# A change to a kernel

A Trainium2 kernel in raw Bass for eight cores. Each change is traced through the code before it is run; then its result is given, and at the end why.

## The inputs

From the reference program:

~~~python
kernel_name = 'mk_seq_preln_d1_jaxref_2048_64ff3f'
~~~

The reference program's inputs, by name, type and shape, before any split over the cores:

~~~text
L0_attn_x: float32 [2, 4096, 2048]
L0_attn_Wqkv: float32 [2048, 6144]
L0_attn_bqkv: float32 [6144]
L0_attn_Wout: float32 [2048, 2048]
L0_attn_bout: float32 [2048]
L0_attn_slopes: float32 [16]
L0_ffn_w_gate: float32 [2048, 8]
L0_ffn_wi_0: float32 [8, 2048, 1024]
L0_ffn_wi_1: float32 [8, 2048, 1024]
L0_ffn_wo: float32 [8, 1024, 2048]
~~~

## The kernel

This version passes the check below. Parts that the changes do not touch are left out, as marked.

~~~python
import contextlib
import numpy as np
import ml_dtypes
import concourse.bass as bass
import concourse.mybir as mybir
from concourse.bass_utils import run_bass_kernel_spmd
F32 = mybir.dt.float32
BF16 = mybir.dt.bfloat16
U32 = mybir.dt.uint32
AF = mybir.ActivationFunctionType
ALU = mybir.AluOpType
P = 128
NT = 8
NPT = 24
NTT = NPT + NT
H = 16
NPAIR = 8
C = 2048
NCH = 16
NE = 8
M = 1024
NHC = 8
KB = 1024
KiB = 1024
NB = 23
NW = 5
NW2 = 4
NCONV = (NE - 1) * NW * 2
BIG = 20000
NMT = 4
NYB = 3
NCR = 8 + 8 + 64 + 64 + NB + NB + 1 + 1 + 1 + NW
def build_program():
    nc = bass.Bass("TRN2", target_bir_lowering=False)
    stack = contextlib.ExitStack()
    def dram(name, shape, dtype, kind):
        return nc.dram_tensor(name, shape, dtype, kind=kind).ap()
    d_x = dram("xs", [KB, C], F32, "ExternalInput")
    d_xp = dram("xp", [NPT * P, C], F32, "ExternalInput")
    d_wkv = dram("wkv_im", [NPAIR, P, NCH * 512], F32, "ExternalInput")
    d_wq = dram("wq_im", [NPAIR, P, NCH * 256], F32, "ExternalInput")
    d_bkv = dram("bkv_im", [NPAIR, 512], F32, "ExternalInput")
    d_bq = dram("bq_im", [P, H], F32, "ExternalInput")
# ... lines 44 to 48 left out
    d_sq = dram("c_sq", [P, 4 * P], BF16, "ExternalInput")
    d_pts = dram("c_pts", [P, 2 * (NPT + 1)], F32, "ExternalInput")
# ... lines 51 to 57 left out
    d_meta = dram("metad", [NE * KB + NB * P, NMT], F32, "Internal")
    d_wb = dram("wbd", [(NE - 1) * NW * P, 4 * C], BF16, "Internal")
    d_aT = dram("aTd", [NPAIR, P, 2 * KB], BF16, "Internal")
    B = 18 * KiB
    def at(name, shape, dtype, off):
        return nc.alloc_sbuf_tensor_at(name, shape, dtype, offset=B + off)
    s_xT = at("s_xT", [P, NTT * C], BF16, 0)
    s_wkv = at("s_wkv", [P, 2 * NCH * 512], BF16, 128 * KiB)
# ... lines 66 to 71 left out
    s_wgf = at("s_wgf", [P, NCH * NE], F32, 160 * KiB)
    o = 176 * KiB
    def nxt(name, shape, dtype):
        nonlocal o
        h = at(name, shape, dtype, o)
        o += (int(np.prod(shape[1:])) * (2 if dtype == BF16 else 4) + 31) // 32 * 32
        return h
    s_qT = nxt("s_qT", [P, 2 * KB], BF16)
    s_qdT = nxt("s_qdT", [P, 2 * KB], BF16)
    s_sq = nxt("s_sq", [P, 4 * P], BF16)
# ... lines 82 to 86 left out
    s_bq = nxt("s_bq", [P, H], F32)
    s_slo = nxt("s_slo", [P, H], F32)
    s_negs = nxt("s_negs", [P, H], F32)
    s_dcoef = nxt("s_dcoef", [P, H], F32)
    s_pts = nxt("s_pts", [P, 2 * (NPT + 1)], F32)
    s_rs = nxt("s_rs", [P, (NPT + 1) * H], F32)
    NKV = 6
    o_kv = o
    s_kv = nxt("s_kv", [P, NKV * 512], BF16)
    NKP = 4
# ... lines 97 to 101 left out
    s_wg = nxt("s_wg", [P, NCH * NE], BF16)
# ... lines 103 to 120 left out
    def nxr(name, shape, dtype):
        nonlocal r
        h = at(name, shape, dtype, r)
        r += (int(np.prod(shape[1:])) * (2 if dtype == BF16 else 4) + 31) // 32 * 32
        return h
    s_lgt = nxr("s_lgt", [P, NE], F32)
    s_max8 = nxr("s_max8", [P, NE], F32)
    s_idx8 = nxr("s_idx8", [P, NE], U32)
    s_idxf = nxr("s_idxf", [P, 2], F32)
    s_dx = nxr("s_dx", [P, 1], F32)
    s_den = nxr("s_den", [P, 1], F32)
    s_oh = nxr("s_oh", [P, 2 * NE], F32)
    s_ohs = nxr("s_ohs", [P, NE], BF16)
    s_rk = nxr("s_rk", [P, NE], F32)
    s_ohr = nxr("s_ohr", [P, 2 * NE], F32)
    s_pos = nxr("s_pos", [P, 2 * 2], U32)
    s_posf = nxr("s_posf", [P, 2], F32)
    s_meta = nxr("s_meta", [P, 2 * 2 * NMT], F32)
    s_sec = nxr("s_sec", [P, 1], F32)
    s_tok = nxr("s_tok", [P, 2], F32)
    s_carry = nxr("s_carry", [P, NE], F32)
    s_cnt = nxr("s_cnt", [P, NE], F32)
    assert r <= o_bkv + 2 * KiB, r - o_bkv
    s_wo = at("s_wo", [P, 4 * 2 * C], BF16, 0)
    s_xg = at("s_xg", [P, 3 * C], BF16, 32 * KiB)
    s_xgT = at("s_xgT", [P, 2 * C], BF16, 44 * KiB)
    s_silu = at("s_silu", [P, 2 * KB], BF16, 52 * KiB)
# ... lines 148 to 172 left out
    def rtcols(n):
        nonlocal q
        q += n
        return s_rt[:, q - n:q]
    c_iota8, c_e1024, c_thr, c_pre = rtcols(8), rtcols(8), rtcols(64), rtcols(64)
    c_b, c_bp, c_p, c_pw, c_pw2, c_w128 = rtcols(NB), rtcols(NB), rtcols(1), rtcols(1), rtcols(1), rtcols(NW)
    def xr(tt):
        return (s_xr0, s_xr1, s_xr2)[tt % 3]
    def xn(tt):
        return s_xn1 if tt % 2 else s_xn0
    def staged(c):
        return s_st1 if c else s_st0
    def piece(c):
        if c < 4:
            return s_wi[:, c * 4 * C:(c + 1) * 4 * C]
        if c < NW:
            return s_wo[:, 0:4 * C]
        return s_wo[:, (c - 1) * C:c * C]
    def wcount(b, c):
        return 16 * (b + 2) if c < NW else 16 * (b + 1)
    c_ident = s_sq[:, 0:P]
    c_diff = s_sq[:, P:2 * P]
    c_tri = s_sq[:, 2 * P:3 * P]
    c_iota = s_sq[:, 3 * P:4 * P]
    pbs = [stack.enter_context(nc.psum_tensor(f"pb{i}", [P, 512], F32)) for i in range(8)]
    def pbank(i, n=512):
        return pbs[i].ap()[:, 0:n]
    def pbankb(i, n):
        return pbs[i].ap().bitcast(BF16)[:, 0:n]
    def sem(name):
        return stack.enter_context(nc.semaphore(name))
    def semn(name, n=2):
        return [sem(name + str(i)) for i in range(n)]
    d_const, d_wkvl, d_wql, d_bkvl = sem("d_const"), semn("d_wkvl"), sem("d_wql"), sem("d_bkvl")
    d_xl, d_aTo, d_aTl, d_wo2l = semn("d_xl", 3), sem("d_aTo"), sem("d_aTl"), semn("d_wo2l", 16)
    d_boutl, d_xrl, d_x1o, d_xno = sem("d_boutl"), semn("d_xrl", 3), semn("d_x1o", 3), semn("d_xno")
    d_init, d_initp, d_rtl, d_cv, d_ms = sem("d_init"), sem("d_initp"), sem("d_rtl"), semn("d_cv"), semn("d_ms")
    d_mt, d_xg, d_w, d_sc = semn("d_mt", 4), semn("d_xg", 3), semn("d_w", NW + NW2), [semn("d_s" + k, NYB) for k in "ab"]
    a_neg, a_con, a_dec, a_qrow, a_std, a_ln, a_te = (sem(n) for n in ("a_neg", "a_con", "a_dec", "a_qrow", "a_std", "a_ln", "a_te"))
    a_kp, a_kt, a_o, a_q = sem("a_kp"), sem("a_kt"), sem("a_o"), sem("a_q")
    a_dx, a_xt, a_sl, a_y = sem("a_dx"), sem("a_xt"), sem("a_sl"), sem("a_y")
    v_own, v_set, v_rs, v_dec = sem("v_own"), sem("v_set"), sem("v_rs"), sem("v_dec")
    v_agg, v_nmr, v_te, v_kv, v_s, v_sbf = (sem(n) for n in ("v_agg", "v_nmr", "v_te", "v_kv", "v_s", "v_sbf"))
    v_scm, v_qd, v_res, v_mx, v_oh, v_pos = (sem(n) for n in ("v_scm", "v_qd", "v_res", "v_mx", "v_oh", "v_pos"))
    v_pr, v_cp = sem("v_pr"), semn("v_cp")
    v_midx, v_widx, v_xt, v_in, v_it, v_y = (sem(n) for n in ("v_midx", "v_widx", "v_xt", "v_in", "v_it", "v_y"))
    p_tp, p_kv, p_su, p_q, p_kt, p_sc, p_o = (sem(n) for n in ("p_tp", "p_kv", "p_su", "p_q", "p_kt", "p_sc", "p_o"))
    p_op, p_g, p_rk = sem("p_op"), sem("p_g"), sem("p_rk")
    p_xt, p_f1, p_it, p_f2 = sem("p_xt"), sem("p_f1"), sem("p_it"), sem("p_f2")
    g_xb = sem("g_xb")
    def xbuf(n):
        return n % 3 if n <= 26 else (n - 27) % 2
    def xprev(n):
        before = [m for m in range(n) if xbuf(m) == xbuf(n)]
        return before[-1] if before else None
    def xuse(n):
        return len([m for m in range(n + 1) if xbuf(m) == xbuf(n)])
    def xtile(n):
        b = xbuf(n)
        return s_xi2[:, :] if b == 2 else s_xi01[:, b * C:(b + 1) * C]
    def xhat(n):
        return s_xh1 if n % 2 else s_xh0
    def tbank(n):
        if n >= 28:
            return 7, 2
        return (4, 5) if n % 2 else (6, 7)
    def units(p):
        if p == 0:
            seq = []
            for t in range(NTT):
                seq.append(("kv", t))
                if t == 25:
                    seq += [("q", 0), ("q", 1)]
                if t == 29:
                    seq += [("q", 2), ("q", 3)]
            return seq
        return [("q", g) for g in range(4)] + [("kv", t) for t in range(NTT)]
    def slots_after(p, unit):
        kind, i = unit
        if kind == "kv":
            return [(p, i - NPT)] if i >= NPT else []
        return [(p - 1, 8 + i)] if p >= 1 else []
    QBANK = (7, 2, 7, 2)
    def kvstep(p, t):
        return NTT * p + t
    def su(p, t):
        return 31 * p + t
    def kvsl(s, a, b):
        base = (s % NKV) * 512
        return s_kv[:, base + a:base + b]
    def kpsl(m, hh):
        base = (m % NKP) * 256 + hh * P
        return s_kp[:, base:base + P]
    def in_slot(j, lag):
        c = j - lag
        return c if 0 <= c < NT else None
    OPBANK = ((0, 1), (3, 7))
    def sync_program(sp):
        def load_x(n):
            if xprev(n) is not None:
                sp.wait_ge(a_ln, xprev(n) + 1)
            src = d_xp[n * P:(n + 1) * P, :] if n < NPT else d_x[(n - NPT) * P:(n - NPT + 1) * P, :]
            sp.dma_start(out=xtile(n), in_=src).then_inc(d_xl[xbuf(n)], 16)
        load_x(0)
        for dst, src in ((s_sq[:], d_sq), (s_pts[:], d_pts), (s_bq[:], d_bq),
                         (s_slo[:], d_slopes.partition_broadcast(P)), (s_wgf[:], d_wg)):
            sp.dma_start(out=dst, in_=src).then_inc(d_const, 16)
        sp.dma_start(out=s_bkv[:], in_=d_bkv[0:1, :].partition_broadcast(P)).then_inc(d_bkvl, 16)
        for n in range(1, NTT):
            load_x(n)
        sp.dma_start(out=d_y[KB:KB + P, :], in_=d_zero).then_inc(d_init, 16)
        sp.dma_start(out=d_meta, in_=d_minit).then_inc(d_init, 16)
        for p in range(1, NPAIR):
            sp.wait_ge(v_kv, NTT * p)
            sp.dma_start(out=s_bkv[:], in_=d_bkv[p:p + 1, :].partition_broadcast(P)).then_inc(d_bkvl, 16)
            sp.wait_ge(a_o, NT * p)
            sp.dma_start(out=d_aT[p - 1], in_=s_aT[:]).then_inc(d_aTo, 16)
        sp.wait_ge(p_q, 4 * NPAIR)
        sp.dma_start(out=s_bout[:], in_=d_bout.partition_broadcast(P)).then_inc(d_boutl, 16)
        for p in range(NPAIR - 1):
            sp.wait_ge(d_aTo, 16 * (NPAIR - 1))
            sp.wait_ge(p_kv, kvstep(NPAIR - 1, 16 + p) + 1)
            sp.dma_start(out=s_aTr[:, p * 2 * KB:(p + 1) * 2 * KB], in_=d_aT[p]).then_inc(d_aTl, 16)
        def load_xr(tt):
            sp.dma_start(out=xr(tt)[:, :], in_=d_x[tt * P:(tt + 1) * P, :]).then_inc(d_xrl[tt % 3], 16)
        sp.wait_ge(p_kv, NTT * NPAIR)
        load_xr(0)
        load_xr(2)
        sp.wait_ge(v_kv, NTT * NPAIR)
        sp.dma_start(out=s_rt[:], in_=d_rt).then_inc(d_rtl, 16)
        sp.wait_ge(v_scm, NT * NPAIR)
        sp.dma_start(out=s_tri2[:], in_=d_tri).then_inc(d_rtl, 16)
        sp.wait_ge(p_o, NT * NPAIR)
        load_xr(1)
        for tt in range(NT):
            if 1 <= tt <= NT - 3:
                sp.wait_ge(d_x1o[(tt - 1) % 3], 16 * ((tt - 1) // 3 + 1))
                load_xr(tt + 2)
            rows = slice(tt * P, (tt + 1) * P)
            sp.wait_ge(v_res, 2 * (tt + 1))
            sp.dma_start(out=d_y[rows, :], in_=xr(tt)[:, :]).then_inc(d_x1o[tt % 3], 16)
            sp.wait_ge(a_ln, NTT + tt + 1)
            sp.dma_start(out=d_xn[rows, :], in_=xn(tt)[:, :]).then_inc(d_xno[tt % 2], 16)
    def pool_program(po):
        def load_wkv(p):
            if p == 1:
                po.wait_ge(a_ln, NTT)
            elif p >= 2:
                po.wait_ge(p_kv, NTT * (p - 1))
            for hf in range(2):
                dst = s_wkv[:, (p % 2) * 8192 + hf * 4096:(p % 2) * 8192 + (hf + 1) * 4096]
                po.dma_start(out=dst, in_=d_wkv[p, :, hf * 4096:(hf + 1) * 4096]).then_inc(d_wkvl[hf], 16)
        def load_wq(p):
            if p == 0:
                po.wait_ge(v_set, 2)
            else:
                po.wait_ge(p_q, 4 * p)
            po.dma_start(out=s_wq[:], in_=d_wq[p]).then_inc(d_wql, 16)
        def convert(i):
            if i >= 2:
                po.wait_ge(d_cv[i % 2], 16 * (i // 2))
            g, cs = i // 2, slice(i % 2 * 2 * C, (i % 2 + 1) * 2 * C)
            po.dma_start(out=d_wb[g * P:(g + 1) * P, cs], in_=d_wffn[(NW + g) * P:(NW + g + 1) * P, cs]).then_inc(d_cv[i % 2], 16)
        load_wkv(0)
        load_wq(0)
        po.dma_start(out=d_xn[KB:KB + P, :], in_=d_zero).then_inc(d_initp, 16)
        for i in range(6):
            po.wait_ge(a_ln, 8 + 4 * i)
            convert(i)
        load_wkv(1)
        for p in range(1, NPAIR):
            load_wq(p)
            if p >= 2:
                for i in range(11 * p - 16, min(11 * p - 5, NCONV)):
                    convert(i)
            if p + 1 < NPAIR:
                load_wkv(p + 1)
        for h in range(H):
            po.wait_ge(p_kv, kvstep(NPAIR - 1, h) + 1)
            po.dma_start(out=s_wo2[:, h * C:(h + 1) * C], in_=d_wout[h * P:(h + 1) * P, :]).then_inc(d_wo2l[h], 16)
        po.wait_ge(p_kv, NTT * NPAIR)
        def load_first(c):
            if c < NW:
                for hf in range(2):
                    cs = slice(hf * 2 * C, (hf + 1) * 2 * C)
                    po.dma_start(out=piece(c)[:, cs], in_=d_wffn[c * P:(c + 1) * P, cs]).then_inc(d_w[c], 16)
            else:
                po.dma_start(out=piece(c), in_=d_wo32[(c - NW) * P:(c - NW + 1) * P, :]).then_inc(d_w[c], 16)
        def scatter_meta(tt):
            par = tt % 2
            po.wait_ge(v_pos, tt + 1)
            for k in range(2):
                po.indirect_dma_start(
                    d_meta, bass.IndirectOffsetOnAxis(ap=s_pos[:, 2 * par + k:2 * par + k + 1], axis=0),
                    s_meta[:, NMT * (2 * par + k):NMT * (2 * par + k + 1)], None).then_inc(d_ms[par], 16)
        def add_bout(tt):
            po.wait_ge(d_xrl[tt % 3], 16 * (tt // 3 + 1))
            po.tensor_tensor(xr(tt)[:, :], xr(tt)[:, :], s_bout[:], ALU.add).then_inc(g_xb, 1)
        for c in range(3):
            load_first(c)
        po.wait_ge(d_boutl, 16)
        po.wait_ge(d_init, 32)
        po.wait_ge(d_initp, 16)
        for tt in range(NT):
# ... lines 377 to 381 left out
        po.wait_ge(d_x1o[0], 48)
        po.wait_ge(a_ln, NTT + 7)
        load_first(3)
        scatter_meta(NT - 2)
        scatter_meta(NT - 1)
        def gather_meta(b):
            po.indirect_dma_start(s_mt[:, NMT * b:NMT * (b + 1)], None, d_meta,
                                  bass.IndirectOffsetOnAxis(ap=s_midx[:, b:b + 1], axis=0)).then_inc(d_mt[b % 4], 16)
        def tokens(b, col=0):
            return bass.IndirectOffsetOnAxis(ap=s_mt[:].bitcast(U32)[:, NMT * b + col:NMT * b + col + 1], axis=0)
        def gather_x(b):
            po.wait_ge(d_mt[b % 4], 16 * (b // 4 + 1))
            if b >= 3:
                po.wait_ge(p_xt, 2 * (b - 2))
            po.indirect_dma_start(s_xg[:, (b % 3) * C:(b % 3 + 1) * C], None, d_xn, tokens(b),
                                  bounds_check=last_tok if b >= 3 else last_x, oob_is_err=False).then_inc(d_xg[b % 3], 16)
        def gather_w2(b, i):
            po.indirect_dma_start(piece(NW + i), None, d_wo32,
                                  bass.IndirectOffsetOnAxis(ap=s_widx2[:, b * NW2 + i:b * NW2 + i + 1], axis=0),
                                  bounds_check=last_row2, oob_is_err=False).then_inc(d_w[NW + i], 16)
        def gather_staged(b, c):
            if b == 1:
                po.wait_ge(v_pr, c + 1)
            else:
                po.wait_ge(v_cp[c], b - 1)
            gather_w(b, c)
        def gather_w(b, c):
            dst = staged(c)[:] if c < 2 else piece(c)
            po.indirect_dma_start(dst, None, d_wb,
                                  bass.IndirectOffsetOnAxis(ap=s_widx[:, b * NW + c:b * NW + c + 1], axis=0),
                                  bounds_check=last_row, oob_is_err=False).then_inc(d_w[c], 16)
        def scatter_y(b, second):
            if second:
                if b >= 1:
                    po.wait_ge(d_sc[0][(b - 1) % NYB], 16 * ((b - 1) // NYB + 1))
            else:
                po.wait_ge(a_y, 2 * (b + 1))
                po.wait_ge(v_y, 2 * (b + 1))
            po.indirect_dma_start(d_y, tokens(b, 2 + second), s_yb[:, (b % NYB) * C:(b % NYB + 1) * C], None,
                                  compute_op=ALU.add, bounds_check=last_tok, oob_is_err=False).then_inc(d_sc[second][b % NYB], 16)
        last_tok, last_x = po.to_reg(KB - 1), po.to_reg(KB + P - 1)
        po.wait_ge(v_midx, 1)
        po.wait_ge(d_ms[0], 16 * NT)
        po.wait_ge(d_ms[1], 16 * NT)
        for b in range(4):
            gather_meta(b)
        po.wait_ge(d_xno[0], 64)
        po.wait_ge(d_xno[1], 64)
        gather_x(0)
        gather_x(1)
        po.wait_ge(p_op, 2 * NT)
        for c in range(4, NW + NW2):
            load_first(c)
        last_row = po.to_reg((NE - 1) * NW * P - 1)
        last_row2 = po.to_reg(NE * NW2 * P - 1)
        po.wait_ge(v_widx, 2)
        for par in range(2):
            po.wait_ge(d_cv[par], 16 * NCONV // 2)
        po.wait_ge(d_x1o[0], 48)
        po.wait_ge(d_x1o[1], 48)
        po.wait_ge(d_x1o[2], 32)
        for b in range(NB):
            if b == 0:
                gather_staged(1, 0)
                gather_staged(1, 1)
            if b + 2 < NB:
                gather_x(b + 2)
            if b + 4 < NB:
                gather_meta(b + 4)
            if b + 2 < NB:
                gather_staged(b + 2, 0)
                gather_staged(b + 2, 1)
            if b + 1 < NB:
                for c in range(2, 4):
                    po.wait_ge(p_f1, 8 * b + 2 * c + 2)
                    gather_w(b + 1, c)
            if b >= 1:
                po.wait_ge(p_f2, 8 * (b - 1) + 4)
                gather_w(b, 4)
                for i in range(NW2):
                    po.wait_ge(p_f2, 8 * (b - 1) + 5 + i)
                    gather_w2(b, i)
                scatter_y(b - 1, 0)
                scatter_y(b - 1, 1)
        scatter_y(NB - 1, 0)
        scatter_y(NB - 1, 1)
        for b in range(NB - NYB, NB):
            po.wait_ge(d_sc[0][b % NYB], 16 * (b // NYB + 1))
            po.wait_ge(d_sc[1][b % NYB], 16 * (b // NYB + 1))
    def scalar_program(act):
        act.wait_ge(v_set, 3)
        for t in range(NPT + 1):
            act.activation(s_rs[:, t * H:(t + 1) * H], s_negs[:], AF.Exp, scale=s_pts[:, t:t + 1]).then_inc(a_con, 1)
        act.activation(s_dcoef[:], s_negs[:], AF.Exp, scale=float(P)).then_inc(a_con, 1)
        def exp_qrow(p):
            for hh in range(2):
                act.activation(s_qrow[:, hh * P:(hh + 1) * P], c_iota, AF.Exp,
                               scale=s_negs[:, 2 * p + hh:2 * p + hh + 1]).then_inc(a_qrow, 1)
        def exp_decay(p):
            if p >= 1:
                act.wait_ge(v_scm, NT * p)
            for hh in range(2):
                act.activation(s_dec[:, hh * P:(hh + 1) * P], c_diff, AF.Exp,
                               scale=s_negs[:, 2 * p + hh:2 * p + hh + 1]).then_inc(a_dec, 1)
        exp_qrow(0)
        exp_decay(0)
        def std(n, par):
            act.wait_ge(v_agg, n + 1)
            act.activation(s_rstd[:, par:par + 1], s_aggr[:, 2 * par + 1:2 * par + 2], AF.Sqrt, bias=s_eps[:]).then_inc(a_std, 1)
        def apply(n, src, dst, par):
            act.wait_ge(v_nmr, n + 1)
            if n >= 2:
                act.wait_ge(p_tp, 2 * (n - 1))
            act.activation(dst, src, AF.Identity, bias=s_nmr[:, par:par + 1], scale=s_rstd[:, par:par + 1]).then_inc(a_ln, 1)
        def evict_t(n):
            act.wait_ge(p_tp, 2 * n + 1)
            act.copy(s_xT[:, n * C:n * C + KB], pbankb(tbank(n)[0], KB)).then_inc(a_te, 1)
        def first_norm(n):
            apply(n, xtile(n), xhat(n)[:, :], n % 2)
        def kprime(p, t):
            s, m = kvstep(p, t), su(p, t)
            act.wait_ge(v_kv, s + 1)
            if p == 0 and t == 0:
                act.wait_ge(v_rs, 1)
            if m >= NKP:
                act.wait_ge(p_su, m - NKP + 1)
            col = min(t, NPT) * H + 2 * p
            act.activation(kpsl(m, 0), kvsl(s, 0, P), AF.Identity, scale=s_rs[:, col:col + 1])
            act.activation(kpsl(m, 1), kvsl(s, P, 2 * P), AF.Identity, scale=s_rs[:, col + 1:col + 2]).then_inc(a_kp, 1)
        def slot(p, j):
            c = in_slot(j, 2)
# ... lines 513 to 519 left out
            if c is not None:
                k = NT * p + c
                act.wait_ge(p_o, k + 1)
                if p == 0 and c == 0:
                    act.wait_ge(p_tp, 2 * NTT)
                if p >= 1 and c == 0:
                    act.wait_ge(d_aTo, 16 * p)
                dst = s_aT[:].rearrange("p (h t) -> p h t", h=2)[:, :, c * P:(c + 1) * P]
                act.copy(dst, pbank(6, 256).rearrange("p (h t) -> p h t", h=2)).then_inc(a_o, 1)
        def evict_q(p, g):
            q = 4 * p + g
            half, hh = g // 2, g % 2
            act.wait_ge(p_q, q + 1)
            if p >= 1:
                act.wait_ge(p_sc, NT * (p - 1) + 4 * (half + 1))
            dst = s_qT[:, hh * KB + half * 512:hh * KB + (half + 1) * 512]
            act.activation(dst, pbank(QBANK[g]), AF.Identity, bias=s_bq[:, 2 * p + hh:2 * p + hh + 1]).then_inc(a_q, 1)
        std(0, 0)
        first_norm(0)
        std(1, 1)
        first_norm(1)
        evict_t(0)
        std(2, 0)
        first_norm(2)
        evict_t(1)
        std(3, 1)
        for p in range(NPAIR):
            for unit in units(p):
                kind, i = unit
                if kind == "kv":
                    if p == 0:
                        if i + 2 < NTT:
                            evict_t(i + 2)
                        if i + 3 < NTT:
                            first_norm(i + 3)
# ... lines 555 to 571 left out
        def evict_t2(tt):
            n = NTT + tt
            act.wait_ge(p_tp, 2 * n + 1)
            act.copy(s_x2T[:, (tt % 2) * C:(tt % 2) * C + KB], pbankb(4, KB)).then_inc(a_te, 1)
        def gate_exp(tt):
            act.wait_ge(v_mx, tt + 1)
            act.activation(s_dx[:], s_max8[:, 0:1], AF.Exp, bias=s_max8[:, 1:2], scale=-1.0).then_inc(a_dx, 1)
        for tt in range(NT):
            n, par = NTT + tt, tt % 2
# ... lines 581 to 583 left out
            if tt >= 2:
                act.wait_ge(d_xno[par], 16 * (tt // 2))
            apply(n, xr(tt)[:, :], xn(tt)[:, :], par)
            if tt >= 1:
# ... lines 588 to 590 left out
        def evict_x(b):
            act.wait_ge(p_xt, 2 * b + 1)
            act.copy(s_xgT[:, (b % 2) * C:(b % 2) * C + KB], pbankb(6, KB)).then_inc(a_xt, 1)
        def silu(b):
            par = b % 2
            act.wait_ge(p_f1, 8 * (b + 1))
            if b >= 2:
                act.wait_ge(v_in, 2 * (b - 1))
            for i in range(2):
                act.activation(s_silu[:, par * KB + i * 512:par * KB + (i + 1) * 512], pbank(i), AF.Silu).then_inc(a_sl, 1)
        def evict_y(b, half):
            act.wait_ge(p_f2, 8 * b + 4 * half + 4)
            if half == 0 and b >= NYB:
                act.wait_ge(d_sc[0][b % NYB], 16 * (b // NYB))
                act.wait_ge(d_sc[1][b % NYB], 16 * (b // NYB))
            y0 = (b % NYB) * C + half * KB
            act.activation(s_yb[:, y0:y0 + 512], pbank(4), AF.Copy, scale=s_mt[:, NMT * b + 1:NMT * b + 2]).then_inc(a_y, 1)
        evict_x(0)
        for b in range(NB):
# ... lines 610 to 616 left out
        evict_y(NB - 1, 0)
        evict_y(NB - 1, 1)
    def vector_program(ve):
        own = 0
        def then_own(inst):
            nonlocal own
            own += 1
            inst.then_inc(v_own, 1)
        ve.memset(s_eps[:], 1e-5).then_inc(v_set, 1)
        ve.wait_ge(d_const, 5 * 16)
        ve.tensor_copy(s_wg[:], s_wgf[:]).then_inc(v_set, 1)
        ve.tensor_scalar(s_negs[:], s_slo[:], -1.0, None, ALU.mult).then_inc(v_set, 1)
        def stats(n, xsl, par):
            stt = s_stat[:, par * 24:par * 24 + 24]
            for q in range(4):
                then_own(ve.bn_stats(stt[:, 6 * q:6 * q + 6], xsl[:, 512 * q:512 * (q + 1)]))
            ve.wait_ge(v_own, own)
            if n >= 2:
                ve.wait_ge(a_ln, n - 1)
            ve.bn_aggr(s_aggr[:, par * 2:par * 2 + 2], stt).then_inc(v_agg, 1)
        def scales(n, par):
            rst = s_rstd[:, par:par + 1]
            ve.wait_ge(a_std, n + 1)
            then_own(ve.reciprocal(rst, rst))
            ve.wait_ge(v_own, own)
            ve.tensor_scalar(s_nmr[:, par:par + 1], s_aggr[:, 2 * par:2 * par + 1], rst, -1.0, ALU.mult, ALU.mult).then_inc(v_nmr, 1)
        def first_stats(n):
            ve.wait_ge(d_xl[xbuf(n)], 16 * xuse(n))
            stats(n, xtile(n), n % 2)
        def evict_t(n):
            ve.wait_ge(p_tp, 2 * n + 2)
            ve.tensor_copy(s_xT[:, n * C + KB:(n + 1) * C], pbankb(tbank(n)[1], KB)).then_inc(v_te, 1)
        def evict_kv(p, t):
            s = kvstep(p, t)
            ve.wait_ge(p_kv, s + 1)
            if t == 0:
                ve.wait_ge(d_bkvl, 16 * (p + 1))
            u = s - NKV
            if u >= 0:
# ... lines 656 to 661 left out
        def mask_decay(p):
            ve.wait_ge(a_dec, 2 * (p + 1))
            ve.tensor_tensor(s_dec[:].rearrange("p (h t) -> p h t", h=2), s_dec[:].rearrange("p (h t) -> p h t", h=2),
                             c_tri.unsqueeze(1).broadcast_to([P, 2, P]), ALU.mult).then_inc(v_dec, 1)
        def first_state(p):
            k = NT * p
            ve.wait_ge(p_su, su(p, NPT))
            if p >= 1:
                ve.wait_ge(v_sbf, k)
                ve.wait_ge(p_o, k - 3)
            ve.tensor_copy(s_S[:], pbank(2, 256)).then_inc(v_s, 1)
            ve.tensor_copy(s_Sbf[:, (k % 4) * 256:(k % 4 + 1) * 256], pbank(2, 256)).then_inc(v_sbf, 1)
        def slot(p, j):
# ... lines 675 to 691 left out
            if c is not None:
# ... lines 693 to 696 left out
                if k >= 2:
                    ve.wait_ge(p_o, k - 1)
                ve.tensor_tensor(s_scm[:, (k % 2) * 256:(k % 2 + 1) * 256], pbank(5, 256), s_dec[:], ALU.mult).then_inc(v_scm, 1)
        def evict_q(p, g):
            q = 4 * p + g
            half, hh = g // 2, g % 2
            ve.wait_ge(a_q, q + 1)
            if g == 0:
                ve.wait_ge(a_qrow, 2 * (p + 1))
            if p >= 1:
                ve.wait_ge(p_o, NT * (p - 1) + 4 * (half + 1))
            dst = s_qdT[:, hh * KB + half * 512:hh * KB + (half + 1) * 512]
            row = s_qrow[:, hh * P:(hh + 1) * P].unsqueeze(1).broadcast_to([P, 4, P])
            ve.scalar_tensor_tensor(dst.rearrange("p (c t) -> p c t", c=4), pbank(QBANK[g]).rearrange("p (c t) -> p c t", c=4),
                                    s_bq[:, 2 * p + hh:2 * p + hh + 1], row, ALU.add, ALU.mult).then_inc(v_qd, 1)
        first_stats(0)
        scales(0, 0)
        first_stats(1)
        scales(1, 1)
        first_stats(2)
        scales(2, 0)
        evict_t(0)
        first_stats(3)
        scales(3, 1)
        evict_t(1)
        ve.wait_ge(a_con, NPT + 2)
        rs3 = s_rs[:].rearrange("p (t h) -> p t h", h=H)
        mask = s_pts[:, NPT + 1:].unsqueeze(2).broadcast_to([P, NPT + 1, H])
        ve.tensor_tensor(rs3, rs3, mask, ALU.mult).then_inc(v_rs, 1)
        mask_decay(0)
        for p in range(NPAIR):
            for unit in units(p):
                kind, i = unit
                if kind == "kv":
                    if p == 0:
                        if i + 2 < NTT:
                            evict_t(i + 2)
                        if i + 4 < NTT:
                            first_stats(i + 4)
# ... lines 736 to 753 left out
        def residual(tt, half):
            ve.wait_ge(p_op, 2 * tt + half + 1)
            if half == 0:
                ve.wait_ge(g_xb, tt + 1)
            for b in range(2):
                cs = slice(half * KB + b * 512, half * KB + (b + 1) * 512)
                res = ve.tensor_tensor(xr(tt)[:, cs], pbank(OPBANK[half][b]), xr(tt)[:, cs], ALU.add)
            res.then_inc(v_res, 1)
        def evict_t2(tt):
            n = NTT + tt
            ve.wait_ge(p_tp, 2 * n + 2)
            ve.tensor_copy(s_x2T[:, (tt % 2) * C + KB:(tt % 2 + 1) * C], pbankb(5, KB)).then_inc(v_te, 1)
        def chain(inst):
            then_own(inst)
            ve.wait_ge(v_own, own)
        oh3 = s_oh[:].rearrange("p (k e) -> p k e", k=2)
        ohr3 = s_ohr[:].rearrange("p (k e) -> p k e", k=2)
        def top2(tt):
            par = tt % 2
            ve.wait_ge(p_g, tt + 1)
            chain(ve.tensor_copy(s_lgt[:], pbank(6, NE)))
            if tt >= 1:
                ve.wait_ge(a_dx, tt)
            ve.max(s_max8[:], s_lgt[:]).then_inc(v_mx, 1)
            ve.wait_ge(v_mx, tt + 1)
            chain(ve.max_index(s_idx8[:], s_max8[:], s_lgt[:]))
            chain(ve.tensor_copy(s_idxf[:], s_idx8[:, 0:2]))
            if tt == 0:
                ve.wait_ge(d_rtl, 32)
                then_own(ve.tensor_copy(s_carry[:], c_e1024))
            then_own(ve.tensor_scalar(s_sec[:], s_idxf[:, 0:1], s_idxf[:, 1:2], float(BIG), ALU.is_gt, ALU.mult))
            for k in range(2):
                then_own(ve.tensor_scalar(oh3[:, k, :], c_iota8, s_idxf[:, k:k + 1], None, ALU.is_equal))
            ve.wait_ge(v_own, own)
            ve.tensor_tensor(s_ohs[:], oh3[:, 0, :], oh3[:, 1, :], ALU.add).then_inc(v_oh, 1)
            ve.wait_ge(a_dx, tt + 1)
            chain(ve.tensor_scalar(s_den[:], s_dx[:], 1.0, None, ALU.add))
            if tt >= 2:
                ve.wait_ge(d_ms[par], 32 * (tt // 2))
            m0 = 2 * NMT * par
            w1, w2 = s_meta[:, m0 + 1:m0 + 2], s_meta[:, m0 + NMT + 1:m0 + NMT + 2]
            chain(ve.reciprocal(w1, s_den[:]))
            then_own(ve.tensor_mul(w2, s_dx[:], w1))
            mu = s_meta[:].bitcast(U32)
            chain(ve.tensor_scalar(s_tok[:, 0:1], c_p, s_sec[:], float(tt * P), ALU.add, ALU.add))
            then_own(ve.tensor_scalar(s_tok[:, 1:2], c_p, s_sec[:], float(BIG + tt * P), ALU.subtract, ALU.add))
            for k in range(2):
                then_own(ve.tensor_scalar(mu[:, m0 + NMT * k:m0 + NMT * k + 1], c_p, float(tt * P), None, ALU.add))
            ve.wait_ge(v_own, own)
            then_own(ve.tensor_copy(mu[:, m0 + 2:m0 + 4], s_tok[:]))
            for k in range(2):
                then_own(ve.tensor_copy(mu[:, m0 + NMT + 2 + k:m0 + NMT + 3 + k], s_tok[:, 1 - k:2 - k]))
            ve.wait_ge(p_rk, tt + 1)
            chain(ve.tensor_tensor(s_rk[:], pbank(2)[:, 0:NE], s_carry[:], ALU.add))
            then_own(ve.tensor_tensor(s_carry[:], pbank(2)[:, NE:2 * NE], s_carry[:], ALU.add))
            chain(ve.tensor_tensor(ohr3, oh3, s_rk[:].unsqueeze(1).broadcast_to([P, 2, NE]), ALU.mult))
            chain(ve.tensor_reduce(s_posf[:], ohr3, mybir.AxisListType.X, ALU.add))
            ve.tensor_copy(s_pos[:, 2 * par:2 * par + 2], s_posf[:]).then_inc(v_pos, 1)
        for tt in range(NT):
            n, par = NTT + tt, tt % 2
            residual(tt, 0)
            if tt >= 2:
                top2(tt - 2)
            residual(tt, 1)
            ve.wait_ge(v_res, 2 * (tt + 1))
            stats(n, xr(tt), par)
            scales(n, par)
            if tt >= 1:
                evict_t2(tt - 1)
# ... lines 823 to 829 left out
        AX = mybir.AxisListType.X
# ... lines 831 to 843 left out
        chain(ve.scalar_tensor_tensor(s_row[:], s_eb[:, 1:NB + 1], float(KB), c_bp, ALU.mult, ALU.add))
        ve.scalar_tensor_tensor(s_midx[:], s_off[:], -float(P), s_row[:], ALU.mult, ALU.add).then_inc(v_midx, 1)
        then_own(ve.tensor_tensor(s_chg[:], s_eb[:, 1:NB + 1], s_eb[:, 0:NB], ALU.is_gt))
        chain(ve.tensor_scalar(s_wr[:], s_eb[:, 1:NB + 1], float(NW * P), c_pw, ALU.mult, ALU.add))
# ... lines 848 to 854 left out
        def evict_x(b):
            ve.wait_ge(p_xt, 2 * b + 2)
            ve.tensor_copy(s_xgT[:, (b % 2) * C + KB:(b % 2 + 1) * C], pbankb(7, KB)).then_inc(v_xt, 1)
        def product(b):
            par = b % 2
            for i in range(2):
                sl = slice(par * KB + i * 512, par * KB + (i + 1) * 512)
                ve.wait_ge(a_sl, 2 * b + i + 1)
                ve.tensor_tensor(s_inter[:, sl], s_silu[:, sl], pbank(2 + i), ALU.mult).then_inc(v_in, 1)
        def evict_i(b):
            ve.wait_ge(p_it, b + 1)
            ve.tensor_copy(s_inT[:, (b % 2) * KB:(b % 2 + 1) * KB], pbankb(0, KB)).then_inc(v_it, 1)
        def evict_y(b, half):
            ve.wait_ge(p_f2, 8 * b + 4 * half + 4)
            if half == 0:
                ve.wait_ge(d_mt[b % 4], 16 * (b // 4 + 1))
                if b >= NYB:
                    ve.wait_ge(d_sc[0][b % NYB], 16 * (b // NYB))
                    ve.wait_ge(d_sc[1][b % NYB], 16 * (b // NYB))
            y0 = (b % NYB) * C + half * KB + 512
            ve.tensor_scalar(s_yb[:, y0:y0 + 512], pbank(5), s_mt[:, NMT * b + 1:NMT * b + 2], None, ALU.mult).then_inc(v_y, 1)
        def prime(c):
            ve.wait_ge(d_w[c], wcount(0, c))
            if c == 1:
                ve.wait_ge(d_ms[0], 16 * NT)
                ve.wait_ge(d_ms[1], 16 * NT)
                ve.wait_ge(v_widx, 2)
            for i in range(4):
                cp = ve.tensor_copy(staged(c)[:, i * C:(i + 1) * C], piece(c)[:, i * C:(i + 1) * C])
            cp.then_inc(v_pr, 1)
        def copy_staged(b, c):
            ve.wait_ge(d_w[c], wcount(b, c))
            ve.wait_ge(p_f1, 8 * (b - 1) + 2 * c + 2)
            if b == 1:
                ve.wait_ge(v_pr, c + 1)
            for i in range(4):
                cp = ve.tensor_copy(piece(c)[:, i * C:(i + 1) * C], staged(c)[:, i * C:(i + 1) * C])
            cp.then_inc(v_cp[c], 1)
# ... lines 893 to 901 left out
                evict_y(b - 1, 0)
            if b + 1 < NB:
                evict_x(b + 1)
            evict_i(b)
            if b >= 1:
                evict_y(b - 1, 1)
        evict_y(NB - 1, 0)
        evict_y(NB - 1, 1)
    def tensor_program(te):
        te.wait_ge(d_const, 5 * 16)
        def transposes(n, banks, src):
            te.wait_ge(a_ln, n + 1)
            for i in range(2):
                for q in range(8):
                    ch = 8 * i + q
                    tp = te.transpose(pbankb(banks[i], KB)[:, q * P:(q + 1) * P], src[:, ch * P:(ch + 1) * P], c_ident)
                tp.then_inc(p_tp, 1)
        def first_transposes(n):
            if n >= 28:
                te.wait_ge(v_qd, 2)
            prev = n - 1 if n >= 29 else n - 2
            if prev >= 0:
                te.wait_ge(a_te, prev + 1)
                te.wait_ge(v_te, prev + 1)
            transposes(n, tbank(n), xhat(n))
        def project_kv(p, t):
            s = kvstep(p, t)
            if s >= 2:
                te.wait_ge(v_kv, s - 1)
            if p == 0:
                te.wait_ge(a_te, t + 1)
                te.wait_ge(v_te, t + 1)
            for ch in range(NCH):
                if t == 0 and ch % 8 == 0:
                    te.wait_ge(d_wkvl[ch // 8], 16 * (p + 1))
                w0 = (p % 2) * 8192 + ch * 512
                mm = te.matmul(pbank(s % 2), s_xT[:, t * C + ch * P:t * C + (ch + 1) * P], s_wkv[:, w0:w0 + 512],
                               start=(ch == 0), stop=(ch == NCH - 1))
            mm.then_inc(p_kv, 1)
        def state(p, t):
            s, m = kvstep(p, t), su(p, t)
            te.wait_ge(a_kp, m + 1)
            if t == 0 and p >= 1:
                te.wait_ge(v_sbf, NT * (p - 1) + 1)
                te.wait_ge(v_qd, 4 * p + 4)
            for hh in range(2):
                mm = te.matmul(pbank(2)[:, hh * P:(hh + 1) * P], kpsl(m, hh), kvsl(s, 256 + hh * P, 256 + (hh + 1) * P),
                               start=(t == 0 and hh == 0), stop=(t == NPT - 1), skip_group_check=True)
            mm.then_inc(p_su, 1)
        def slot(p, j):
# ... lines 952 to 999 left out
        def project_q(p, g):
            half, hh = g // 2, g % 2
            q = 4 * p + g
            if g == 0:
                te.wait_ge(d_wql, 16 * (p + 1))
            if p == 0:
                if g == 0:
# ... lines 1007 to 1038 left out
        def transposes2(tt):
            n = NTT + tt
            te.wait_ge(a_te, n)
            te.wait_ge(v_te, n)
            transposes(n, (4, 5), xn(tt))
        def gate(tt):
            n = NTT + tt
            te.wait_ge(a_te, n + 1)
            te.wait_ge(v_te, n + 1)
            if tt >= 1:
                te.wait_ge(v_oh, tt)
            for ch in range(NCH):
                mm = te.matmul(pbank(6, NE), s_x2T[:, (tt % 2) * C + ch * P:(tt % 2) * C + (ch + 1) * P],
                               s_wg[:, ch * NE:(ch + 1) * NE], start=(ch == 0), stop=(ch == NCH - 1))
            mm.then_inc(p_g, 1)
        def rank(tt):
            if tt == 0:
                te.wait_ge(d_rtl, 32)
            te.wait_ge(v_oh, tt + 1)
            if tt >= 1:
                te.wait_ge(v_pos, tt)
            te.matmul(pbank(2)[:, 0:NE], s_tri2[:, 0:P], s_ohs[:], start=True, stop=True, skip_group_check=True)
            te.matmul(pbank(2)[:, NE:2 * NE], s_tri2[:, P:2 * P], s_ohs[:], start=False, stop=True,
                      skip_group_check=True).then_inc(p_rk, 1)
        first_transposes(0)
        first_transposes(1)
        for p in range(NPAIR):
            for unit in units(p):
                kind, i = unit
                if kind == "kv":
                    if p == 0 and i + 2 < NTT:
                        first_transposes(i + 2)
                    project_kv(p, i)
                    if 1 <= i <= NPT:
                        state(p, i - 1)
                else:
                    project_q(p, i)
                for sl in slots_after(p, unit):
                    slot(*sl)
        last = NPAIR - 1
        te.wait_ge(v_kv, NTT * NPAIR)
        project_out(0, 0, range(14))
        slot(last, 8)
# ... lines 1082 to 1087 left out
        for tt in range(NT):
# ... lines 1089 to 1105 left out
        def transposes_x(b):
            te.wait_ge(d_xg[b % 3], 16 * (b // 3 + 1))
            if b >= 1:
                te.wait_ge(a_xt, b)
                te.wait_ge(v_xt, b)
            for i in range(2):
                for q in range(8):
                    ch = 8 * i + q
                    tp = te.transpose(pbankb(6 + i, KB)[:, q * P:(q + 1) * P],
                                      s_xg[:, (b % 3) * C + ch * P:(b % 3) * C + (ch + 1) * P], c_ident)
                tp.then_inc(p_xt, 1)
        def transposes_i(b):
            te.wait_ge(v_in, 2 * (b + 1))
            for hc in range(NHC):
                tp = te.transpose(pbankb(0, KB)[:, hc * P:(hc + 1) * P],
                                  s_inter[:, (b % 2) * KB + hc * P:(b % 2) * KB + (hc + 1) * P], c_ident)
            tp.then_inc(p_it, 1)
        def ffn1(b):
# ... lines 1124 to 1128 left out
            for ch in range(NCH):
                if ch % 4 == 0:
                    if ch < 8 and b >= 1:
                        te.wait_ge(v_cp[ch // 4], b)
                    else:
                        te.wait_ge(d_w[ch // 4], wcount(b, ch // 4))
                lhs = s_xgT[:, (b % 2) * C + ch * P:(b % 2) * C + (ch + 1) * P]
                for i in range(4):
# ... lines 1137 to 1174 left out
_PROG_CACHE = {}
def _get_program():
    if "prog" not in _PROG_CACHE:
        _PROG_CACHE["prog"] = build_program()
    return _PROG_CACHE["prog"]
# ... lines 1180 to 1245 left out
def kernel(L0_attn_x, L0_attn_Wqkv, L0_attn_bqkv, L0_attn_Wout, L0_attn_bout,
           L0_attn_slopes, L0_ffn_w_gate, L0_ffn_wi_0, L0_ffn_wi_1, L0_ffn_wo):
    nc = _get_program()
    in_maps = make_in_maps(L0_attn_x, L0_attn_Wqkv, L0_attn_bqkv, L0_attn_Wout, L0_attn_bout,
                           L0_attn_slopes, L0_ffn_w_gate, L0_ffn_wi_0, L0_ffn_wi_1, L0_ffn_wo)
    res = run_bass_kernel_spmd(nc, in_maps, core_ids=list(range(8)))
    shards = [res.results[r]["y"][:KB] for r in range(8)]
    out = np.stack(shards, axis=0).reshape(2, 4 * KB, C).astype(np.float32)
    return out
~~~

## The check

Each version is built for the chip and then run in the instruction-level simulator with its race detector on. The run must end, and the outputs must be finite and agree with the reference within bounds. A version can fail by a data race, a semaphore race, a deadlock, NaN or inf, wrong values, a read of memory that it has not written, or a refusal by the build. The simulator fills memory that was never written with NaN and refuses most reads of bytes that still belong to an earlier tile.

## Change 1, to the kernel above

~~~diff
--- before.py
+++ after.py
@@ -133,9 +133,9 @@
     s_ohs = nxr("s_ohs", [P, NE], BF16)
     s_rk = nxr("s_rk", [P, NE], F32)
     s_ohr = nxr("s_ohr", [P, 2 * NE], F32)
-    s_pos = nxr("s_pos", [P, 2 * 2], U32)
+    s_pos = nxr("s_pos", [P, NT * 2], U32)
     s_posf = nxr("s_posf", [P, 2], F32)
-    s_meta = nxr("s_meta", [P, 2 * 2 * NMT], F32)
+    s_meta = nxr("s_meta", [P, NT * 2 * NMT], F32)
     s_sec = nxr("s_sec", [P, 1], F32)
     s_tok = nxr("s_tok", [P, 2], F32)
     s_carry = nxr("s_carry", [P, NE], F32)
@@ -203,7 +203,7 @@
         return stack.enter_context(nc.semaphore(name))
     def semn(name, n=2):
         return [sem(name + str(i)) for i in range(n)]
-    d_const, d_wkvl, d_wql, d_bkvl = sem("d_const"), semn("d_wkvl"), sem("d_wql"), sem("d_bkvl")
+    d_id, d_const, d_wkvl, d_wql, d_bkvl = sem("d_id"), sem("d_const"), semn("d_wkvl", 4), sem("d_wql"), sem("d_bkvl")
     d_xl, d_aTo, d_aTl, d_wo2l = semn("d_xl", 3), sem("d_aTo"), sem("d_aTl"), semn("d_wo2l", 16)
     d_boutl, d_xrl, d_x1o, d_xno = sem("d_boutl"), semn("d_xrl", 3), semn("d_x1o", 3), semn("d_xno")
     d_init, d_initp, d_rtl, d_cv, d_ms = sem("d_init"), sem("d_initp"), sem("d_rtl"), semn("d_cv"), semn("d_ms")
@@ -274,7 +274,8 @@
             src = d_xp[n * P:(n + 1) * P, :] if n < NPT else d_x[(n - NPT) * P:(n - NPT + 1) * P, :]
             sp.dma_start(out=xtile(n), in_=src).then_inc(d_xl[xbuf(n)], 16)
         load_x(0)
-        for dst, src in ((s_sq[:], d_sq), (s_pts[:], d_pts), (s_bq[:], d_bq),
+        sp.dma_start(out=s_sq[:], in_=d_sq).then_inc(d_id, 16)
+        for dst, src in ((s_pts[:], d_pts), (s_bq[:], d_bq),
                          (s_slo[:], d_slopes.partition_broadcast(P)), (s_wgf[:], d_wg)):
             sp.dma_start(out=dst, in_=src).then_inc(d_const, 16)
         sp.dma_start(out=s_bkv[:], in_=d_bkv[0:1, :].partition_broadcast(P)).then_inc(d_bkvl, 16)
@@ -314,17 +315,20 @@
             sp.wait_ge(a_ln, NTT + tt + 1)
             sp.dma_start(out=d_xn[rows, :], in_=xn(tt)[:, :]).then_inc(d_xno[tt % 2], 16)
     def pool_program(po):
-        def load_wkv(p):
+        def load_wkv(p, quarters=range(4)):
             if p == 1:
                 po.wait_ge(a_ln, NTT)
             elif p >= 2:
                 po.wait_ge(p_kv, NTT * (p - 1))
-            for hf in range(2):
-                dst = s_wkv[:, (p % 2) * 8192 + hf * 4096:(p % 2) * 8192 + (hf + 1) * 4096]
-                po.dma_start(out=dst, in_=d_wkv[p, :, hf * 4096:(hf + 1) * 4096]).then_inc(d_wkvl[hf], 16)
+            for q in quarters:
+                if p == 2:
+                    po.wait_ge(d_wkvl[q], 32)
+                dst = s_wkv[:, (p % 2) * 8192 + q * 2048:(p % 2) * 8192 + (q + 1) * 2048]
+                po.dma_start(out=dst, in_=d_wkv[p, :, q * 2048:(q + 1) * 2048]).then_inc(d_wkvl[q], 16)
         def load_wq(p):
             if p == 0:
                 po.wait_ge(v_set, 2)
+                po.wait_ge(a_ln, 8)
             else:
                 po.wait_ge(p_q, 4 * p)
             po.dma_start(out=s_wq[:], in_=d_wq[p]).then_inc(d_wql, 16)
@@ -335,16 +339,21 @@
             po.dma_start(out=d_wb[g * P:(g + 1) * P, cs], in_=d_wffn[(NW + g) * P:(NW + g + 1) * P, cs]).then_inc(d_cv[i % 2], 16)
         load_wkv(0)
         load_wq(0)
+        done = 0
+        for i in range(4):
+            po.wait_ge(a_ln, 14 + 4 * i)
+            convert(done)
+            done += 1
+        load_wkv(1, range(2))
+        load_wq(1)
+        load_wkv(1, range(2, 4))
         po.dma_start(out=d_xn[KB:KB + P, :], in_=d_zero).then_inc(d_initp, 16)
-        for i in range(6):
-            po.wait_ge(a_ln, 8 + 4 * i)
-            convert(i)
-        load_wkv(1)
         for p in range(1, NPAIR):
-            load_wq(p)
             if p >= 2:
-                for i in range(11 * p - 16, min(11 * p - 5, NCONV)):
-                    convert(i)
+                load_wq(p)
+                for i in range(11):
+                    convert(done)
+                    done += 1
             if p + 1 < NPAIR:
                 load_wkv(p + 1)
         for h in range(H):
@@ -363,8 +372,8 @@
             po.wait_ge(v_pos, tt + 1)
             for k in range(2):
                 po.indirect_dma_start(
-                    d_meta, bass.IndirectOffsetOnAxis(ap=s_pos[:, 2 * par + k:2 * par + k + 1], axis=0),
-                    s_meta[:, NMT * (2 * par + k):NMT * (2 * par + k + 1)], None).then_inc(d_ms[par], 16)
+                    d_meta, bass.IndirectOffsetOnAxis(ap=s_pos[:, 2 * tt + k:2 * tt + k + 1], axis=0),
+                    s_meta[:, NMT * (2 * tt + k):NMT * (2 * tt + k + 1)], None).then_inc(d_ms[par], 16)
         def add_bout(tt):
             po.wait_ge(d_xrl[tt % 3], 16 * (tt // 3 + 1))
             po.tensor_tensor(xr(tt)[:, :], xr(tt)[:, :], s_bout[:], ALU.add).then_inc(g_xb, 1)
@@ -423,12 +432,14 @@
         po.wait_ge(v_midx, 1)
         po.wait_ge(d_ms[0], 16 * NT)
         po.wait_ge(d_ms[1], 16 * NT)
-        for b in range(4):
-            gather_meta(b)
+        gather_meta(0)
+        gather_meta(1)
         po.wait_ge(d_xno[0], 64)
         po.wait_ge(d_xno[1], 64)
         gather_x(0)
         gather_x(1)
+        gather_meta(2)
+        gather_meta(3)
         po.wait_ge(p_op, 2 * NT)
         for c in range(4, NW + NW2):
             load_first(c)
@@ -448,9 +459,6 @@
                 gather_x(b + 2)
             if b + 4 < NB:
                 gather_meta(b + 4)
-            if b + 2 < NB:
-                gather_staged(b + 2, 0)
-                gather_staged(b + 2, 1)
             if b + 1 < NB:
                 for c in range(2, 4):
                     po.wait_ge(p_f1, 8 * b + 2 * c + 2)
@@ -463,16 +471,15 @@
                     gather_w2(b, i)
                 scatter_y(b - 1, 0)
                 scatter_y(b - 1, 1)
+            if b + 2 < NB:
+                gather_staged(b + 2, 0)
+                gather_staged(b + 2, 1)
         scatter_y(NB - 1, 0)
         scatter_y(NB - 1, 1)
         for b in range(NB - NYB, NB):
             po.wait_ge(d_sc[0][b % NYB], 16 * (b // NYB + 1))
             po.wait_ge(d_sc[1][b % NYB], 16 * (b // NYB + 1))
     def scalar_program(act):
-        act.wait_ge(v_set, 3)
-        for t in range(NPT + 1):
-            act.activation(s_rs[:, t * H:(t + 1) * H], s_negs[:], AF.Exp, scale=s_pts[:, t:t + 1]).then_inc(a_con, 1)
-        act.activation(s_dcoef[:], s_negs[:], AF.Exp, scale=float(P)).then_inc(a_con, 1)
         def exp_qrow(p):
             for hh in range(2):
                 act.activation(s_qrow[:, hh * P:(hh + 1) * P], c_iota, AF.Exp,
@@ -483,8 +490,6 @@
             for hh in range(2):
                 act.activation(s_dec[:, hh * P:(hh + 1) * P], c_diff, AF.Exp,
                                scale=s_negs[:, 2 * p + hh:2 * p + hh + 1]).then_inc(a_dec, 1)
-        exp_qrow(0)
-        exp_decay(0)
         def std(n, par):
             act.wait_ge(v_agg, n + 1)
             act.activation(s_rstd[:, par:par + 1], s_aggr[:, 2 * par + 1:2 * par + 2], AF.Sqrt, bias=s_eps[:]).then_inc(a_std, 1)
@@ -534,11 +539,18 @@
                 act.wait_ge(p_sc, NT * (p - 1) + 4 * (half + 1))
             dst = s_qT[:, hh * KB + half * 512:hh * KB + (half + 1) * 512]
             act.activation(dst, pbank(QBANK[g]), AF.Identity, bias=s_bq[:, 2 * p + hh:2 * p + hh + 1]).then_inc(a_q, 1)
+        act.wait_ge(v_set, 1)
         std(0, 0)
         first_norm(0)
+        evict_t(0)
+        act.wait_ge(v_set, 3)
+        for t in range(NPT + 1):
+            act.activation(s_rs[:, t * H:(t + 1) * H], s_negs[:], AF.Exp, scale=s_pts[:, t:t + 1]).then_inc(a_con, 1)
+        act.activation(s_dcoef[:], s_negs[:], AF.Exp, scale=float(P)).then_inc(a_con, 1)
+        exp_qrow(0)
+        exp_decay(0)
         std(1, 1)
         first_norm(1)
-        evict_t(0)
         std(2, 0)
         first_norm(2)
         evict_t(1)
@@ -623,9 +635,6 @@
             own += 1
             inst.then_inc(v_own, 1)
         ve.memset(s_eps[:], 1e-5).then_inc(v_set, 1)
-        ve.wait_ge(d_const, 5 * 16)
-        ve.tensor_copy(s_wg[:], s_wgf[:]).then_inc(v_set, 1)
-        ve.tensor_scalar(s_negs[:], s_slo[:], -1.0, None, ALU.mult).then_inc(v_set, 1)
         def stats(n, xsl, par):
             stt = s_stat[:, par * 24:par * 24 + 24]
             for q in range(4):
@@ -711,14 +720,18 @@
                                     s_bq[:, 2 * p + hh:2 * p + hh + 1], row, ALU.add, ALU.mult).then_inc(v_qd, 1)
         first_stats(0)
         scales(0, 0)
+        evict_t(0)
+        ve.wait_ge(d_id, 16)
+        ve.wait_ge(d_const, 4 * 16)
+        ve.tensor_copy(s_wg[:], s_wgf[:]).then_inc(v_set, 1)
+        ve.tensor_scalar(s_negs[:], s_slo[:], -1.0, None, ALU.mult).then_inc(v_set, 1)
         first_stats(1)
         scales(1, 1)
         first_stats(2)
         scales(2, 0)
-        evict_t(0)
         first_stats(3)
+        evict_t(1)
         scales(3, 1)
-        evict_t(1)
         ve.wait_ge(a_con, NPT + 2)
         rs3 = s_rs[:].rearrange("p (t h) -> p t h", h=H)
         mask = s_pts[:, NPT + 1:].unsqueeze(2).broadcast_to([P, NPT + 1, H])
@@ -769,7 +782,6 @@
         oh3 = s_oh[:].rearrange("p (k e) -> p k e", k=2)
         ohr3 = s_ohr[:].rearrange("p (k e) -> p k e", k=2)
         def top2(tt):
-            par = tt % 2
             ve.wait_ge(p_g, tt + 1)
             chain(ve.tensor_copy(s_lgt[:], pbank(6, NE)))
             if tt >= 1:
@@ -788,9 +800,7 @@
             ve.tensor_tensor(s_ohs[:], oh3[:, 0, :], oh3[:, 1, :], ALU.add).then_inc(v_oh, 1)
             ve.wait_ge(a_dx, tt + 1)
             chain(ve.tensor_scalar(s_den[:], s_dx[:], 1.0, None, ALU.add))
-            if tt >= 2:
-                ve.wait_ge(d_ms[par], 32 * (tt // 2))
-            m0 = 2 * NMT * par
+            m0 = 2 * NMT * tt
             w1, w2 = s_meta[:, m0 + 1:m0 + 2], s_meta[:, m0 + NMT + 1:m0 + NMT + 2]
             chain(ve.reciprocal(w1, s_den[:]))
             then_own(ve.tensor_mul(w2, s_dx[:], w1))
@@ -808,7 +818,7 @@
             then_own(ve.tensor_tensor(s_carry[:], pbank(2)[:, NE:2 * NE], s_carry[:], ALU.add))
             chain(ve.tensor_tensor(ohr3, oh3, s_rk[:].unsqueeze(1).broadcast_to([P, 2, NE]), ALU.mult))
             chain(ve.tensor_reduce(s_posf[:], ohr3, mybir.AxisListType.X, ALU.add))
-            ve.tensor_copy(s_pos[:, 2 * par:2 * par + 2], s_posf[:]).then_inc(v_pos, 1)
+            ve.tensor_copy(s_pos[:, 2 * tt:2 * tt + 2], s_posf[:]).then_inc(v_pos, 1)
         for tt in range(NT):
             n, par = NTT + tt, tt % 2
             residual(tt, 0)
@@ -908,7 +918,7 @@
         evict_y(NB - 1, 0)
         evict_y(NB - 1, 1)
     def tensor_program(te):
-        te.wait_ge(d_const, 5 * 16)
+        te.wait_ge(d_id, 16)
         def transposes(n, banks, src):
             te.wait_ge(a_ln, n + 1)
             for i in range(2):
@@ -932,8 +942,8 @@
                 te.wait_ge(a_te, t + 1)
                 te.wait_ge(v_te, t + 1)
             for ch in range(NCH):
-                if t == 0 and ch % 8 == 0:
-                    te.wait_ge(d_wkvl[ch // 8], 16 * (p + 1))
+                if t == 0 and ch % 4 == 0:
+                    te.wait_ge(d_wkvl[ch // 4], 16 * (p + 1))
                 w0 = (p % 2) * 8192 + ch * 512
                 mm = te.matmul(pbank(s % 2), s_xT[:, t * C + ch * P:t * C + (ch + 1) * P], s_wkv[:, w0:w0 + 512],
                                start=(ch == 0), stop=(ch == NCH - 1))
@@ -1061,14 +1071,16 @@
             te.matmul(pbank(2)[:, NE:2 * NE], s_tri2[:, P:2 * P], s_ohs[:], start=False, stop=True,
                       skip_group_check=True).then_inc(p_rk, 1)
         first_transposes(0)
-        first_transposes(1)
         for p in range(NPAIR):
             for unit in units(p):
                 kind, i = unit
                 if kind == "kv":
-                    if p == 0 and i + 2 < NTT:
+                    if p == 0 and 1 <= i < NTT - 2:
                         first_transposes(i + 2)
                     project_kv(p, i)
+                    if p == 0 and i == 0:
+                        first_transposes(1)
+                        first_transposes(2)
                     if 1 <= i <= NPT:
                         state(p, i - 1)
                 else:
~~~

### Trace

1. Hunks in order.
 - `s_pos` and `s_meta` get one slot per token tile (NT=8) instead of two.
 - `d_id` is split from `d_const`, which now counts four DMAs. `d_wkvl` has four semaphores.
 - `load_wkv` goes by quarters, with a `d_wkvl[q] >= 32` wait at p=2. `load_wq(0)` also waits `a_ln >= 8`.
 - The convert schedule is rewritten, `load_wq(1)` sits between the halves of `load_wkv(1)`, and the `d_xn` zero DMA moves.
 - `scatter_meta` indexes by tt. `gather_meta(2)` and `(3)` move after `gather_x(1)`. `gather_staged(b + 2, c)` moves to the end of the Pool loop body.
 - ACT and DVE do norm 0 and `evict_t(0)` before the constants. DVE does `evict_t(1)` before `scales(3, 1)`.
 - `top2` drops its `d_ms` wait.
 - PE waits `d_id`, waits per quarter, and runs transposes 1 and 2 after `project_kv(0, 0)`.

2. Space. `s_pos` is 16*4 = 64 bytes (was 32 padded), and `s_meta` 64*4 = 256 (was 64): +224 bytes. The `nxr` tensors now sum to 864 bytes. The start value of `r` is left out, and the bound is `assert r <= o_bkv + 2 * KiB`. If `r` starts at or near `o_bkv`, 864 fits under 2048. Semaphores rise by three, from 119 by count to 122, below the 256 on the core, of which some are reserved (Trainium skill, Key Constraints).

3. Can `top2` overwrite a slot a scatter still reads, now that `ve.wait_ge(d_ms[par], ...)` is gone? At tt=0 `m0`=0, at tt=3 24, at tt=7 56, ending at 64. `s_pos` uses columns 0:2, 6:8 and 14:16. No slot is written twice, and the scatter uses `2 * tt + k` after `v_pos >= tt+1`. Columns 0 to 3 of both rows are written before `v_pos`. No remaining printed line of `top2` uses `par`. `d_ms[par]` still totals 4*2*16 = 128 = `16 * NT`, and only that total is waited on. Closed. One residue: `prime(1)` alone waits for `d_ms`, which hints that the staged buffers overlap this area; their offsets are left out.

4. Constants. `d_const` now reaches 64, and DVE waits `4 * 16`; both printed waits for 80 are gone. PE reads `c_ident` from `s_sq`, covered by `d_id`. `s_wg` is read by PE only in `gate`, after `v_te` values that follow DVE's copy. ACT reads `s_pts`, `c_iota` and `c_diff` only after `v_set >= 3`, which DVE raises after waiting for both `d_id` and `d_const`. `s_eps` is covered by `act.wait_ge(v_set, 1)`. The mask's `c_tri` is covered by DVE's own wait. Each read has its writer ordered.

5. Does ACT's early `first_norm(0)` harm `s_wgf`, at 160 KiB and now read later? Offsets of `s_xh0` and `s_wq` are left out. `load_wq(0)` waits `v_set >= 2`, which points to `s_wq` covering `s_wgf`. `s_wq` is live from t=25, while `xhat` is written through n=31, so those two cannot share bytes. `evict_t(0)` writes `s_xT`, bytes below 128 KiB. No conflict is shown.

6. Start-up, run by hand.
 - ACT `std(0)` gets `v_agg` 1; DVE `scales(0)` gets `a_std` 1; `first_norm(0)` makes `a_ln` 1.
 - PE transposes 0 into banks 6 and 7. ACT evicts bank 6 at `p_tp` 1, DVE bank 7 at `p_tp` 2.
 - PE `project_kv(0, 0)` needs `a_te` 1, `v_te` 1 and the wkv quarters. DVE raises `v_set` 3; ACT does its constants.
 - `std(1)`/`scales(1)` give `a_ln` 2. `first_norm(2)` needs `p_tp` 2, already there, and gives `a_ln` 3.
 - PE transposes 1 into banks 4, 5 and 2 into 6, 7, the latter after `a_te` 1 and `v_te` 1.

7. Is there a cycle at tile 3? ACT `evict_t(1)` needs `p_tp` 3 and DVE `evict_t(1)` needs 4; both come from PE after `project_kv(0, 0)`. Then ACT `std(3)` needs `v_agg` 4, raised before DVE's `evict_t(1)`, and DVE `scales(3)` gets `a_std` 4. DVE next gets `a_con` 26 and `a_dec` 2, already issued. In unit 0 ACT's `first_norm(3)` needs `v_nmr` 4 and gives `a_ln` 4, for PE's transposes 3 at i=1. PE at i=29 runs transposes 31. Each of 0..31 is transposed once, in order, so `p_tp` numbers hold. Buffers: `bn_aggr(2)` waits `a_ln` 1; `std(3)` follows `first_norm(1)`, hence `v_nmr` 2; `xh0` reuse waits `p_tp` 2.

8. Pool's first phase. `load_wq(0)` waits `a_ln` 8, reached about unit 4, well before the q units at t=25. Converts 0..3 wait 14, 18, 22, 26. `load_wkv(1, range(2))` waits 32. `load_wq(1)` waits `p_q` 4, from pair 0's q units, which need only wq(0). The second half follows; PE needs it after pair 1's q units. Converts: 4 + 6*11 = 70 = `NCONV`, so the final `d_cv` counts of 560 are met. The zero DMA still precedes `d_initp >= 16`.

9. Can two loads share `d_wkvl[q]`?
 - p=1 issues after `a_ln` 32, which needs `p_tp` 60, after PE has seen all quarters at 16.
 - p=2 is held by `d_wkvl[q] >= 32`, so p=1 has landed.
 - At p=3 `p_kv` 64 alone says nothing of p=2's load, but convert(6) waits `d_cv[0] >= 48`, which includes convert(4), issued after `load_wkv(2)`. The Trainium skill (DMA) says all 16 engines post on SWDGE and that each strongly ordered increment lands after every earlier write of its engine. So p=2's data and counts are in.
 - Later p likewise have 11 converts between.
 Buffer reuse stays under `p_kv`. Closed.

10. `gather_meta(2)` and `(3)`: `gather_x(0)` and `(1)` need only tables 0 and 1; `gather_x(2)` waits `d_mt[2]`. `gather_meta(4)` is issued after `gather_x(0)` saw `d_mt[0]` at 16. No race.

11. Does the late `gather_staged` close a cycle?
 - b=0: `gather_w(1, 2)` and `(1, 3)` wait `p_f1` 6 and 8 from ffn1(0), fed by `load_first`. Then `gather_staged(2, c)` waits `v_cp[c]` 1, whose `copy_staged(1, c)` needs 48 on `d_w[c]`, from `gather_staged(1, c)` at loop start.
 - b=10: it waits behind `scatter_y(9)`, needing `a_y` and `v_y` 20, hence ffn2(9). Block 12's copy is the first consumer. The printed DVE tail puts `evict_y(b - 1, 1)` in iteration b, so block 9 is finished in iteration 10, ahead of a copy for block 12 that needs ffn1(11).
 - b=20 issues block 22; b=21 and 22 issue none.
 The exact place of `copy_staged` and PE's FFN order are left out. Staged reuse is still guarded by `v_cp[c]`, and `d_w` counts are unchanged.

12. Forecast. No printed line yields a fault. The riskiest new access is the quartered weight load sharing a semaphore across pairs, closed by `po.wait_ge(d_wkvl[q], 32)` and the converts after it. Remaining doubt: the left-out FFN ordering and staged offsets. The version is expected to pass.

Verdict before the run: it passes the check (chance of passing: 86 in 100).

### Result

The version passed the check.

## Why change 1 passed

A near version failed with a semaphore race:

~~~text
SemaphoreRace: PE (I-8067) waits for semaphore $104 d_wkvl2 >= 32, which can be met by Pool (I-324) (incremented it to 32) and also by Pool (I-330) (incremented it to 48): on hardware the wait may pass after either.
~~~

From that version to this one:

~~~diff
--- before.py
+++ after.py
@@ -322,4 +322,6 @@
                 po.wait_ge(p_kv, NTT * (p - 1))
             for q in quarters:
+                if p == 2:
+                    po.wait_ge(d_wkvl[q], 32)
                 dst = s_wkv[:, (p % 2) * 8192 + q * 2048:(p % 2) * 8192 + (q + 1) * 2048]
                 po.dma_start(out=dst, in_=d_wkv[p, :, q * 2048:(q + 1) * 2048]).then_inc(d_wkvl[q], 16)
~~~

The weak point is `d_wkvl[q]`, which gains 16 from each pair's load, while PE waits `16 * (p + 1)`: 32 for pair 1. The Pool's order is now `load_wkv(1, range(2))`, `load_wq(1)`, `load_wkv(1, range(2, 4))`, then `load_wkv(2)`. The only other gate on the last is `po.wait_ge(p_kv, NTT * (p - 1))`, 32, which says pair 0 is finished and nothing about pair 1's load landing.

The near version lacked `po.wait_ge(d_wkvl[q], 32)`. Its message names `d_wkvl2`: each pair's load adds 16 to it, so I-324, which raises it to 32, is pair 1's quarter 2, and I-330, which raises it to 48, is pair 2's. With the wait, Pool adds the third 16 only after the second is complete.

The rule comes from the message. The Trainium skill's DMA page gives the chip's reason: two DMAs in flight on one semaphore can fill a count before the first has fully landed.

In the kernel before the change both halves of pair 1 were issued before `load_wq(1)`, and `project_q` waits `te.wait_ge(d_wql, 16 * (p + 1))` before PE reaches pair 1's weights. That likely ordered them, and also quarters 0 and 1 here; quarters 2 and 3 now come after `load_wq(1)`. For p at least 3, eleven converts with their `d_cv` waits stand between loads.

The trace in hindsight. The forecast was right. Step 9 decided it: `p_kv` "alone says nothing" of a load, p=2 is held by the wait for 32, and at p=3 convert(6) waits for `d_cv[0]` at 48, which includes convert(4), issued after `load_wkv(2)`. Those numbers hold on recount.

Step 3's "`prime(1)` alone waits for `d_ms`" holds only among the `prime` calls: Pool also has `po.wait_ge(d_ms[0], 16 * NT)` and the same for `d_ms[1]`, before the metadata gathers. The verdict did not use it.

Step 2's start of `r`, step 5's offsets of `s_xh0` and `s_wq`, and step 11's FFN order rested on left-out lines. The result settles that the build accepts the space and that this run meets neither a reported overlap nor a deadlock; the chip was not run.

To carry over. When a weight load is split into quarters and some are issued after another DMA whose wait had covered them, check for each semaphore that the next pair's load is ordered after the previous count is complete, or after the wait for that count; a wait on the consumer of an older buffer shows neither.
